# A change to a kernel

A Trainium2 kernel in raw Bass. Each change is traced through the code before it is run; then its result is given, and at the end why.

## The inputs

The reference program's inputs, by name, type and shape:

~~~text
L0_attn_hidden_states: float32 [1, 2048, 512]
L0_attn_q_w: float32 [512, 512]
L0_attn_q_b: float32 [512]
L0_attn_k_w: float32 [512, 512]
L0_attn_k_b: float32 [512]
L0_attn_v_w: float32 [512, 512]
L0_attn_v_b: float32 [512]
L0_attn_o_w: float32 [512, 512]
L0_attn_o_b: float32 [512]
L0_ffn_sw1: float32 [256, 512]
L0_ffn_swg: float32 [256, 512]
L0_ffn_sw2: float32 [512, 256]
L0_ffn_rw1: float32 [16, 256, 128]
L0_ffn_rwg: float32 [16, 256, 128]
L0_ffn_rw2: float32 [16, 128, 256]
L0_ffn_Wg: float32 [16, 512]
L0_ffn_Wdown: float32 [128, 512]
L0_ffn_Wup: float32 [512, 128]
L0_ffn_biases: float32 [16]
L1_attn_w_qkv: float32 [512, 1536]
L1_attn_w_out: float32 [512, 512]
L1_attn_q_gamma: float32 [32]
L1_attn_k_gamma: float32 [32]
L1_ffn_w_router: float32 [512]
L1_ffn_wq: float32 [512, 2048]
L1_ffn_bq: float32 [2048]
L1_ffn_wk: float32 [512, 1024]
L1_ffn_bk: float32 [1024]
L1_ffn_wv: float32 [512, 1024]
L1_ffn_bv: float32 [1024]
L1_ffn_wo: float32 [2048, 512]
L1_ffn_w_gate: float32 [512, 2048]
L1_ffn_w_up: float32 [512, 2048]
L1_ffn_w_down: float32 [2048, 512]
L1_ffn_ln1_w: float32 [512]
L1_ffn_ln2_w: float32 [512]
~~~

## The kernel

This version passes the check below. Parts that the changes do not touch are left out, as marked.

~~~python
from contextlib import ExitStack
import numpy as np
import concourse.bass as bass
from concourse import mybir
P = 128
F32 = mybir.dt.float32
F32R = mybir.dt.float32r
BF16 = mybir.dt.bfloat16
U32 = mybir.dt.uint32
I32 = mybir.dt.int32
ALU = mybir.AluOpType
ACT = mybir.ActivationFunctionType
AX = mybir.AxisListType.X
T = 2048
D = 512
NT = T // P
NC = D // P
TB = 512
NB = T // TB
BT = TB // P
BANK = 512
# ... lines 22 to 24 left out
H0, HD = 16, 32
# ... lines 26 to 28 left out
SEL = T // 8
NS = SEL // P
NHQ, NHK, HDF = 16, 8, 128
INTER = 2048
def raw(ap):
    return ap.bitcast(F32)
class Chain:
    def __init__(self, eng, sem):
        self.eng, self.sem, self.n = eng, sem, 0
# ... lines 38 to 41 left out
def mm3(pe, out, parts, start=True, stop=True, **kw):
    last = None
    for n, ((ah, al), (bh, bl)) in enumerate(parts):
        end = n == len(parts) - 1
        pe.matmul(out, ah, bh, start=start and n == 0, stop=False, **kw)
        pe.matmul(out, ah, bl, start=False, stop=False, **kw)
        last = pe.matmul(out, al, bh, start=False, stop=stop and end, **kw)
    return last
def mm32(pe, out, parts, start=True, stop=True, **kw):
    last = None
    for n, (a, b) in enumerate(parts):
        last = pe.matmul(out, a, b, start=start and n == 0, stop=stop and n == len(parts) - 1, **kw)
# ... lines 54 to 57 left out
    def sb(self, name, shape, dt=F32):
        return self.stack.enter_context(self.nc.sbuf_tensor(self.tag + name, shape, dt))
# ... lines 60 to 98 left out
class SplitWeights:
    def __init__(self, G, M, tag, jobs, cols=1024, ring=2, stage=None, first=0, held=0):
        self.ring, self.first, self.held = ring, first, held
        self.w_in = [G.sem(f"{tag}w_in{n}") for n in range(ring)]
        self.w_hi, self.w_lo = G.sem(tag + "w_hi"), G.sem(tag + "w_lo")
        self.pieces, self.upto = [], []
        for hi, lo, src in jobs:
            chunks, n = src.shape[1], src.shape[2]
            step = max(1, min(chunks, cols // n))
            for c in range(0, chunks, step):
                part = slice(c * n, (c + step) * n)
                self.pieces.append((hi[:, part], lo[:, part], src[:, c:c + step, :]))
            self.upto.append(len(self.pieces))
        self.stage = stage or M.sb(tag + "stage", [P, ring, max(p[0].shape[1] for p in self.pieces)])
    def at(self, n):
        return self.stage[:, (n + self.first) % self.ring, 0:self.pieces[n][0].shape[1]]
    def load(self, queue, first=0, end=None):
        for n in range(first, len(self.pieces) if end is None else end):
            src = self.pieces[n][2]
            if n >= self.ring:
                queue.wait_ge(self.w_lo, n - self.ring + 1)
            queue.dma_start(self.at(n).rearrange("p (c n) -> p c n", c=src.shape[1]), src
                            ).then_inc(self.w_in[n % self.ring], 16)
    def high(self, act, first=0, end=None):
        for n in range(first, len(self.pieces) if end is None else end):
            hi = self.pieces[n][0]
            if n >= self.held:
                act.wait_ge(self.w_in[n % self.ring], 16 * ((n - self.held) // self.ring + 1))
            act.activation(hi, self.at(n), ACT.Copy).then_inc(self.w_hi, 1)
    def low(self, dve, first=0, end=None):
        for n in range(first, len(self.pieces) if end is None else end):
            hi, lo = self.pieces[n][:2]
            dve.wait_ge(self.w_hi, n + 1)
            dve.tensor_tensor(lo, self.at(n), raw(hi), ALU.subtract).then_inc(self.w_lo, 1)
    def ready(self, pe, job):
        pe.wait_ge(self.w_lo, self.upto[job])
def stage_keys(nc, G, I, S, weights):
# ... lines 136 to 139 left out
    k_mm, v_mm, kx_ready, e_ready, r_ready = (G.sem("kv_" + n) for n in ("k_mm", "v_mm", "kx", "e", "r"))
# ... lines 141 to 144 left out
    G.wt_out = G.sem("kv_wtout")
# ... lines 146 to 151 left out
    with ExitStack() as stack:
        M = Memory(nc, stack, "kv_")
# ... lines 154 to 172 left out
        def x(t, c):
            cols = slice(t * P, (t + 1) * P)
            return xTh[:, c, cols], xTl[:, c, cols]
# ... lines 176 to 202 left out
            def transposes(t):
                pe.wait_ge(xn_ready, t + 1)
                if t >= 2:
                    pe.wait_ge(lo_ready, t - 1)
                for c in range(NC):
                    last = pe.transpose(pss[XT[t % 2]][:, c * P:(c + 1) * P],
                                        xn[:, t % RING, c * P:(c + 1) * P], G.ident[:, :])
                last.then_inc(xt_ready, 1)
# ... lines 211 to 268 left out
        def _(act):
# ... lines 270 to 279 left out
            def high(t):
                act.wait_ge(xt_ready, t + 1)
                act.activation(xTh[:, :, t * P:(t + 1) * P], turned(t), ACT.Copy).then_inc(hi_ready, 1)
# ... lines 283 to 346 left out
            def low(t):
                dve.wait_ge(hi_ready, t + 1)
                cols = slice(t * P, (t + 1) * P)
                dve.tensor_tensor(xTl[:, :, cols], turned(t), raw(xTh[:, :, cols]), ALU.subtract).then_inc(lo_ready, 1)
# ... lines 351 to 415 left out
        G.sum_of = sum_of
# ... lines 417 to 424 left out
def stage_experts(nc, G, I, S):
    xl_mm, xl_hi, xl_lo = (G.sem("ex_" + n) for n in ("xl_mm", "xl_hi", "xl_lo"))
    w_in, wb_in = ([G.sem(f"ex_{n}{k}") for k in range(2)] for n in ("w_in", "wb_in"))
    w_hi, w_lo, g_mm, u_mm, rw_done = (G.sem("ex_" + n) for n in ("w_hi", "w_lo", "g_mm", "u_mm", "rw"))
# ... lines 429 to 434 left out
    with ExitStack() as stack:
        M = Memory(nc, stack, "ex_")
# ... lines 437 to 447 left out
        G.acc = acc
# ... lines 449 to 454 left out
        def _(sp):
            def load(e, par, early):
                if not early:
                    sp.wait_ge(w_lo, e - 1)
                sp.dma_start(ws[:, par, :], I["ew"][bass.ds(e, 1), :, :].rearrange("a p n -> (a p) n")
                             ).then_inc(w_in[par], 16)
                if not early:
                    sp.wait_ge(rw_done, (e - 1) * U)
                sp.dma_start(wb[:, par, :], S.wscr[bass.ds(e, 1), :].rearrange("a n -> (a n)").partition_broadcast(P)
                             ).then_inc(wb_in[par], 16)
# ... lines 465 to 518 left out
        def _(act):
# ... lines 520 to 532 left out
            def high(i, k):
                n = i * 2 * U + k
                act.wait_ge(h_done, n + 1)
                wait(act, down_done, n - RING + 1)
                act.activation(hh[:, k % RING, :], h[:, k % RING, :], ACT.Copy).then_inc(hh_done, 1)
# ... lines 538 to 559 left out
            def low(i, k):
                n = i * 2 * U + k
                pool.wait_ge(hh_done, n + 1)
                wait(pool, down_done, n - RING + 1)
                pool.tensor_tensor(hl[:, k % RING, :], h[:, k % RING, :], raw(hh[:, k % RING, :]), ALU.subtract
                                   ).then_inc(hl_done, 1)
# ... lines 566 to 573 left out
        def _(dve):
# ... lines 575 to 580 left out
            for b in range(NB):
                cols = slice(b * TB, (b + 1) * TB)
                dve.wait_ge(xl_hi, b + 1)
                dve.tensor_tensor(xll[:, cols], acc[b][:, :], raw(xlh[:, cols]), ALU.subtract).then_inc(xl_lo, 1)
# ... lines 585 to 609 left out
def stage_attend0(nc, G, I):
    q_mm, e_done, r_done, qp_done, z_mm, zi_done, zs_mm, zs_sb, a_mm, at_done, link, b_in = (
        G.sem("at_" + n) for n in ("q_mm", "e", "r", "qp", "z_mm", "zi", "zs_mm", "zs_sb", "a_mm", "at", "link", "b_in"))
    n_done, nqb_done, qh_done, ql_done, kv_hi, kv_lo, pair_done, second_done = (
# ... lines 614 to 619 stand in the diff
        weights = SplitWeights(G, M, "o0s_", [
            (h[:, :], l[:, :], I[n + "T"].rearrange("(c p) n -> p c n", p=P))
            for n, (h, l) in (("sw1", G.sw["sw1"]), ("swg", G.sw["swg"]), ("o", (qh, ql)))], cols=D, ring=NC, stage=G.stage)
        shared = weights.upto[1]
        cuts = [0, shared // 2, shared, shared + 2, shared + 4]
        assert cuts[-1] == len(weights.pieces)
# ... lines 626 to 630 left out
        second4, second = M.sb("second4", [P, NC]), M.sb("second", [P, 1])
        ks64 = M.sb("ks64", [P, NC, 2 * HD])
        zi, zs = M.sb("zi", [P, TB]), M.sb("zs", [P, 2, TB])
        zh, zz = M.sb("zh", [P, TB], F32R), M.sb("zz", [P, 2, TB], F32R)
        block = stack.enter_context(nc.Block())
        UN = NB * NC
        def feature(n):
            return qph[:, n % NC, :], qpl[:, n % NC, :]
# ... lines 639 to 641 left out
        def _(sp):
            sp.dma_start(qb[:, :], I["q_b"]).then_inc(b_in, 16)
            weights.load(sp)
        @block.tensor
        def _(pe):
            def queries(b, groups):
                cols = slice(b * TB, (b + 1) * TB)
                for g in groups:
# ... lines 650 to 652 left out
                    mm3(pe, G.ps[4 + n % 2][:, :], [((qh[:, c * D + g * P:c * D + (g + 1) * P], ql[:, c * D + g * P:c * D + (g + 1) * P]),
                                                 (G.xTh[:, c, cols], G.xTl[:, c, cols])) for c in range(NC)]).then_inc(q_mm, 1)
# ... lines 655 to 712 left out
        def _(act):
# ... lines 714 to 718 left out
            def high(n):
                act.wait_ge(qp_done, n + 1)
                wait(act, a_mm, n - NC + 1)
                act.activation(feature(n)[0], G.X[:, n, :], ACT.Copy).then_inc(qh_done, 1)
# ... lines 723 to 818 left out
def stage_output0(nc, G, I, S):
    names = ("r", "t", "h", "hh", "hl", "ath", "atl", "o_mm", "x1")
# ... lines 821 to 827 stand in the diff
    RING = 4
    xn_stored = [G.sem(f"b_xn_stored{n}") for n in range(RING)]
    with ExitStack() as stack:
        M = Memory(nc, stack, "o0_")
        w = dict(G.sw, o=(G.wqh, G.wql))
        jobs = []
        for name, src, cols in (("sw2", "sw2T", 2 * D), ("up", "wupT", D)):
# ... lines 835 to 837 left out
        weights = SplitWeights(G, M, "o0w_", jobs, cols=D, ring=NC, stage=G.stage)
        QUERIES = weights.upto[1]
        PIECES = weights.upto[2]
# ... lines 841 to 852 left out
        def split(b, g):
            cols = slice(b * TB, (b + 1) * TB)
# ... lines 855 to 858 left out
        def halves_at(b, k):
            if b == 0:
# ... lines 861 to 867 stand in the diff
        def _(sp):
            weights.load(sp, 0, NC)
            sp.dma_start(wr[:, :], I["w_router"].partition_broadcast(P)).then_inc(wr_in, 16)
            sp.dma_start(ob[:, :], I["o_b"].partition_broadcast(P)).then_inc(b_in, 16)
# ... lines 872 to 878 left out
                sp.dma_start(S.r[t * P:(t + 1) * P, :], G.X[:, t, :]).then_inc(r_stored, 16)
# ... lines 880 to 886 stand in the diff
                if t >= 1:
                    store(t - 1)
                if 1 <= t < NT - 1:
# ... lines 890 to 899 stand in the diff
        @block.gpsimd
        def _(pool):
            pool.wait_ge(b_in, 16)
            def biased(t):
                pool.wait_ge(x_in[t % 2], 16 * (t // 2 + 1))
                pool.tensor_tensor(xr[:, t % 2, :], xr[:, t % 2, :], ob[:, :], ALU.add).then_inc(xb_done, 1)
# ... lines 906 to 944 left out
            def transposes(t):
                pe.wait_ge(xn_ready, t + 1)
                if t < 2:
                    pe.wait_ge(h_done, 3)
                wait(pe, lo_ready, t - 1)
                for c in range(NC):
                    last = pe.transpose(G.ps[6 + t % 2][:, c * P:(c + 1) * P], xn[:, t % RING, c * P:(c + 1) * P],
                                        G.ident[:, :])
                last.then_inc(xt_ready, 1)
# ... lines 954 to 976 left out
        def _(act):
# ... lines 978 to 983 left out
            def highs(n):
                b, half = n // 2, n % 2
                act.wait_ge(h_done, n + 1)
                wait(act, o_mm, (b - 1) * BT)
                act.activation(hsh[:, b % 2, half, :], r[n % 2], ACT.Copy).then_inc(hh_done, 1)
            def attended(b, groups):
                if groups:
                    act.wait_ge(u_mm, 4 * (b + 1))
                for g in groups:
                    act.activation(split(b, g)[0], G.X[:, b * NC + g, :], ACT.Copy).then_inc(ath_done, 1)
            def normal(t):
# ... lines 995 to 1000 left out
                    act.wait_ge(xn_stored[t % RING], 16 * (t // RING))
# ... lines 1002 to 1007 stand in the diff
                               ACT.Copy).then_inc(hi_ready, 1)
            rectified(0)
            rectified(1)
            attended(0, (0, 1))
            highs(0)
            attended(0, (2, 3))
            highs(1)
            rectified(2)
            weights.high(act, 0, QUERIES)
            highs(2)
            for t in range(NT):
                b, k = t // BT, t % BT
                if t >= 2:
# ... lines 1021 to 1038 stand in the diff
            def gated(n):
                dve.wait_ge(t_done, n + 1)
                dve.wait_ge(u_mm, 2 * n + 2)
                dve.tensor_tensor(r[n % 2], G.ps[gate_bank(n) + 1][:, :], r[n % 2], ALU.mult).then_inc(h_done, 1)
            def lows(n):
                b, half = n // 2, n % 2
                dve.wait_ge(hh_done, n + 1)
                dve.tensor_tensor(hsl[:, b % 2, half, :], r[n % 2], raw(hsh[:, b % 2, half, :]), ALU.subtract
                                  ).then_inc(hl_done, 1)
            def attended(b, groups):
                for g in groups:
                    dve.wait_ge(ath_done, b * NC + g + 1)
                    hi, lo = split(b, g)
                    dve.tensor_tensor(lo, G.X[:, b * NC + g, :], raw(hi), ALU.subtract).then_inc(atl_done, 1)
            def total(t):
                dve.wait_ge(o_mm, t + 1)
                dve.wait_ge(xb_done, t + 1)
# ... lines 1056 to 1063 left out
            def scales(t):
                s = slice(t % 2, t % 2 + 1)
# ... lines 1066 to 1070 left out
            def low(t):
                dve.wait_ge(hi_ready, t + 1)
# ... lines 1073 to 1078 stand in the diff
                dve.wait_ge(xn_ready, t + 1)
                wait(dve, sc_done, t)
# ... lines 1081 to 1084 left out
            attended(0, (0, 1))
# ... lines 1086 to 1092 left out
            for t in range(NT):
# ... lines 1094 to 1096 left out
                if t >= 2:
                    low(t - 2)
# ... lines 1099 to 1133 stand in the diff
        y, t1, t2 = (M.sb(n, [P, 2, D]) for n in ("y", "t1", "t2"))
# ... lines 1135 to 1140 stand in the diff
        def store_heads(queue, t, k):
            for part, turned in enumerate((yh, yl)):
                queue.dma_start(S.qk[k, part, :, t * P:(t + 1) * P].rearrange("(g p) t -> p g t", p=P),
                                raw(turned[:, t % 2, k, :, :])).then_inc(qk_out[t % 2], 16)
        block = stack.enter_context(nc.Block())
        @block.sync
        def _(sp):
            def first_pair(b):
                for k in range(2):
                    sp.wait_ge(qk_out[k], 64 * (2 * b + 2))
                cols = slice(b * TB, (b + 1) * TB)
                for dst, which in ((G.q0, 0), (G.k0, 1)):
                    for n, part in enumerate((0, which, 1 - which)):
                        sp.dma_start(raw(dst[n * HD:(n + 1) * HD, :, cols]),
                                     S.qk[which, part, 0:2 * HD, cols].rearrange("(h d) t -> d h t", h=2)
                                     ).then_inc(first_in, 16)
# ... lines 1157 to 1171 stand in the diff
                    store_heads(sp, t, k)
                if t == BT:
                    sp.wait_ge(score_sb, 1)
                    sp.dma_start(S.score.rearrange("(t p) -> t p", p=P), scores).then_inc(score_out, 16)
                if t in (0, 1):
                    store_values(t)
                if 3 <= t < NT - 1:
# ... lines 1179 to 1184 stand in the diff
        def _(pe):
            def x(t, c):
                cols = slice(t * P, (t + 1) * P)
                return G.xTh[:, c, cols], G.xTl[:, c, cols]
            def product(t, n, bank):
                return mm3(pe, G.ps[bank], [(x(t, c), (w[n][0][:, c * D:(c + 1) * D], w[n][1][:, c * D:(c + 1) * D]))
                                            for c in range(NC)])
            def transposes(t):
                for k in range(2):
                    pe.wait_ge(y_done, 2 * t + k + 1)
                    wait(pe, hl_done, 2 * (t - 1) + k + 1)
                    if t == 0 and k == 1:
                        pe.wait_ge(score_sb, 1)
                    for g in range(NC):
                        last = pe.transpose(G.ps[6 + k][:, g * P:(g + 1) * P], y[:, k, g * P:(g + 1) * P], G.ident[:, :])
                    last.then_inc(yt_mm, 1)
            def queries(t):
                if t >= 2:
                    pe.wait_ge(sum_done, 2 * (t - 2) + 1)
                    product(t, "q", 2 * (t % 2)).then_inc(q_mm, 1)
# ... lines 1205 to 1223 stand in the diff
                else:
                    product(t, "v", 4 + t % 2).then_inc(v_mm, 1)
            pe.transpose(G.ps[7][0:NT, 0:P], G.score[:, :], G.ident[:, :]).then_inc(score_mm, 1)
# ... lines 1227 to 1234 left out
            for t in range(3, NT):
                queries(t)
                keys(t)
                transposes(t - 1)
# ... lines 1239 to 1246 stand in the diff
                for k in range(2):
                    act.wait_ge(yt_mm, 2 * t + k + 1)
                    if t >= 2:
                        act.wait_ge(qk_out[t % 2], 64 * (t // 2))
                    act.activation(yh[:, t % 2, k, :, :], G.ps[6 + k].rearrange("p (g n) -> p g n", g=NC),
                                   ACT.Copy).then_inc(hh_done, 1)
            def squares(t, k):
                if k == 1:
                    act.wait_ge(k_mm, t + 1)
                elif t >= 2:
                    act.wait_ge(q_mm, t - 1)
                wait(act, ms_done, t)
                act.activation(sq[:, k, :], G.ps[2 * (t % 2) + k], ACT.Square).then_inc(sq_done, 1)
# ... lines 1260 to 1280 stand in the diff
            value(0)
            root(1)
            high(0)
# ... lines 1284 to 1287 left out
            high(1)
            for t in range(3, NT):
# ... lines 1290 to 1292 left out
                high(t - 1)
# ... lines 1294 to 1301 stand in the diff
        @block.gpsimd
        def _(pool):
            pool.wait_ge(tab_in, 48)
# ... lines 1305 to 1309 left out
            pool.memset(vs[:, :, :, HD:2 * HD], 1.0).then_inc(ones_done, 1)
            for t in range(NT):
                pool.wait_ge(rs_done, t + 1)
                for k in range(2):
                    pool.wait_ge(sum_done, 2 * t + k + 1)
                    wait(pool, yt_mm, 2 * (t - 1) + k + 1)
                    pool.tensor_tensor(y[:, k, :].rearrange("p (h d) -> p h d", h=H0),
                                       t2[:, k, :].rearrange("p (h d) -> p h d", h=H0),
                                       rs[:, t % 2, k, :].unsqueeze(2).to_broadcast([P, H0, HD]), ALU.mult).then_inc(y_done, 1)
                if t == NT // 2:
# ... lines 1320 to 1329 stand in the diff
                    dve.tensor_tensor(yl[:, t % 2, k, :, :], G.ps[6 + k].rearrange("p (g n) -> p g n", g=NC),
                                      raw(yh[:, t % 2, k, :, :]), ALU.subtract).then_inc(hl_done, 1)
            def means(t):
                dve.wait_ge(sq_done, 2 * (t + 1))
                chain.done(dve.reduce_sum(ms[:, :, :], sq[:, :, :].rearrange("p k (h d) -> p k h d", h=H0), axis=AX))
# ... lines 1335 to 1340 left out
            def turned(t, k):
# ... lines 1342 to 1346 left out
                dve.tensor_tensor(t1[:, k, :].rearrange("p (h d) -> p h d", h=H0), q4,
                                  tab[:, k, 0, t, :].unsqueeze(1).to_broadcast([P, H0, HD]), ALU.mult)
                for m in range(2):
                    sin = tab[:, k, 1, t, m * half:(m + 1) * half].unsqueeze(1).to_broadcast([P, H0, half])
                    last = dve.tensor_tensor(r4[:, :, m * half:(m + 1) * half],
                                             q4[:, :, (1 - m) * half:(2 - m) * half], sin, ALU.mult)
# ... lines 1353 to 1363 stand in the diff
                turned(t, 0)
# ... lines 1365 to 1369 left out
class Plan:
    def __init__(self, b):
# ... lines 1372 to 1376 left out
        for qt in range(q0, q1):
            first = max(0, qt - back)
# ... lines 1379 to 1391 left out
def stage_attend1(nc, G, I, S):
# ... lines 1393 to 1403 left out
    q_in, k_in, v_in = ([G.sem(f"l1_{n}{k}") for k in range(2)] for n in ("q_in", "k_in", "v_in"))
# ... lines 1405 to 1407 left out
    w_in, w_hi, w_lo, on, ohi = (G.sem("l1_" + n) for n in ("w_in", "w_hi", "w_lo", "on", "ohi"))
    first_in, far_ones = G.sem("l1_first_in"), G.sem("l1_far_ones")
# ... lines 1410 to 1412 left out
    PR = 4
# ... lines 1414 to 1428 stand in the diff
        count, rank, sel = M.sb("count", [P, NT, 3]), M.sb("rank", [P, NT]), M.sb("sel", [P, NT], BF16)
        place, numi, ordi = M.sb("place", [P, NT]), M.sb("numi", [P, NT], I32), M.sb("ordi", [P, SEL], I32)
        order, before = M.sb("order", [P, SEL]), M.sb("before", [P, P])
# ... lines 1432 to 1438 stand in the diff
            par, b = (u // NB) % 2, u % NB
            pair = i * 2 + u // NB
            return par, b, pair * KEYS + keys_before[b], pair * CHUNKS + chunks_before[b], pair * NB + b
        @block.sync
        def _(sp):
            def load(pair, par, early):
                if not early:
                    sp.wait_ge(av_mm, (pair - 1) * KEYS)
                rows = bass.ds(pair * 2 * HD, 2 * HD)
                for dst, which, sem in ((q, 0, q_in[par]), (k, 1, k_in[par])):
                    for n, part in enumerate((0, which, 1 - which)):
                        sp.dma_start(raw(dst[par][n * HD:(n + 1) * HD, :, :]),
                                     S.qk[which, part, rows, :].rearrange("(h d) t -> d h t", h=2)).then_inc(sem, 16)
                load_values(pair, par)
# ... lines 1453 to 1464 left out
            for n in range(2):
                sp.wait_ge(G.qk_out[n], 64 * NT // 2)
                sp.wait_ge(G.v_out[n], 16 * NT // 2)
# ... lines 1468 to 1692 left out
        def _(act):
# ... lines 1694 to 1712 left out
            def rows(i, n):
                u, kind, h = sequence[n][:3]
                if kind == "rows":
                    par, b, _, _, no = unit(i, u)
                    act.wait_ge(mr_mm, no + 1)
                    for h in range(2):
                        act.activation(q[par][K3:KM, h, b * TB:(b + 1) * TB], G.ps[5 + n % MB][h * HD:h * HD + 2, :],
                                       ACT.Copy).then_inc(mr_sb, 1)
            for at in due(0, -1, False):
                rows(*at)
            def body(i, first, last):
                for u in range(2 * NB):
                    for j in range(0, len(plans[u % NB].keys), 2):
# ... lines 1726 to 1733 left out
                        if last and u == 2 * NB - 1 and j == len(plans[u % NB].keys) - 2:
                            for g in range(NC):
                                act.wait_ge(on, g + 1)
                                act.activation(G.out_oh[:, g, :], G.out_o[:, g, :], ACT.Copy).then_inc(ohi, 1)
                        if last and u == NB + 1 and j < 4:
# ... lines 1739 to 1741 left out
                            act.activation(G.out_wh[:, half], wraw[:, j:j + 2, :].rearrange("p c n -> p (c n)"),
                                           ACT.Copy).then_inc(w_hi, 1)
                if last:
                    output(i, 2 * NB - 1)
            looped(act, PAIRS // 2, body)
# ... lines 1747 to 1754 stand in the diff
            dve.tensor_copy(edges[:, 0:P], G.upper[:, :]).then_inc(kones, 1)
            dve.wait_ge(kones, 1)
            def reduce(i, n):
# ... lines 1758 to 1765 left out
                if diag or edge:
                    dve.memset(carry[:, n % 4, :], 0.0)
                    masked = edges[:, BANK + P - width:BANK + P] if diag else edges[:, 0:width]
                    dve.tensor_tensor_reduce(cutoff[:, n % 4, 0:width], G.ps[5 + n % MB][:, 0:width], masked, 1.0, NEG,
                                             ALU.add, ALU.max, mx[:, h, m, c:c + 1]).then_inc(a_red, 1)
                else:
                    dve.reduce_max(mx[:, h, m, c:c + 1], G.ps[5 + n % MB][:, 0:width], axis=AX).then_inc(a_red, 1)
                if chunks_upto[n] == (u // NB) * CHUNKS + chunks_before[u % NB] + plans[u % NB].chunks:
                    negate(i, u)
            def negate(i, u):
# ... lines 1776 to 1778 left out
                dve.tensor_reduce(nm[:, :, :], mx[:, :, :, 0:pieces], AX, ALU.max, negate=True).then_inc(nm_done, 1)
# ... lines 1780 to 1782 left out
                dve.tensor_copy(rows[:, :, :, 0:1], nm[:, :, :].unsqueeze(3)).then_inc(mh_done, 1)
                dve.wait_ge(mh_done, no + 1)
                dve.tensor_tensor(rows[:, :, :, 1:2], nm[:, :, :].unsqueeze(3), raw(rows[:, :, :, 0:1]),
                                  ALU.subtract).then_inc(m_done, 1)
# ... lines 1787 to 1863 left out
        self.ring, self.ring32 = G.ring, G.ring32
# ... lines 1865 to 1869 left out
        self.b_in = G.sem("ro_b_in")
# ... lines 1871 to 1897 left out
def stage_output1(nc, G, I, S, R, out):
    ohi, olo, on, o_mm, res, link = (G.sem("o1_" + n) for n in ("hi", "lo", "on", "mm", "res", "link"))
# ... lines 1900 to 1905 left out
    with ExitStack() as stack:
        M = Memory(nc, stack, "o1_")
# ... lines 1908 to 1962 left out
        def _(act):
            def high(b, g):
                act.wait_ge(on, (b - 1) * NC + g + 1)
                if b >= 3:
                    act.wait_ge(o_mm, (b - 1) * BT)
                act.activation(oh[b][:, g, :], o[b][:, g, :], ACT.Copy).then_inc(ohi, 1)
# ... lines 1969 to 1985 left out
            def low(b, g):
                dve.wait_ge(ohi, (b - 1) * NC + g + 1)
                dve.tensor_tensor(ol[b][:, g, :], o[b][:, g, :], raw(oh[b][:, g, :]), ALU.subtract).then_inc(olo, 1)
# ... lines 1989 to 2029 left out
def stage_routed(nc, G, I, R, out):
    names = ("tab_mm", "tab", "qk_mm", "turn", "y", "hTh", "hTl", "vwh", "vwl", "v_mm", "v", "link")
    tab_mm, tab_done, qk_mm, turn_done, y_done, hTh_done, hTl_done, vwh_done, vwl_done, v_mm, v_done, link = (
# ... lines 2033 to 2051 left out
    with ExitStack() as stack:
        M = Memory(nc, stack, "ro_")
# ... lines 2054 to 2071 left out
        t1, cosT, sinT = M.sb("t1", [P, 3, SEL]), M.sb("cosT", [P, SEL]), M.sb("sinT", [P, SEL])
        pr, pt = M.sb("pr", [P, 3, 3 * P]), M.sb("pt", [P, 2, 3 * P])
        M.sb("room", [P, (z_at + 16 * KB - nc.sbuf_base) // 4])
        nm, ssum, rsum = (M.sb(n, [P, 3, NS]) for n in ("nm", "ssum", "rsum"))
# ... lines 2076 to 2107 left out
        def _(sp):
# ... lines 2109 to 2111 left out
            for w, name in ((1, "w_up"), (0, "w_gate")):
# ... lines 2113 to 2116 left out
                part = WA[:, w * NC * INTER:(w + 1) * NC * INTER].rearrange("p (c n) -> p c n", c=NC)
# ... lines 2118 to 2125 left out
        def _(pool):
# ... lines 2127 to 2130 left out
            def value_low(p):
                whole, hi, low = value_piece(p)
                pool.wait_ge(vwh_done, p + 1)
                pool.tensor_tensor(low, whole, raw(hi), ALU.subtract).then_inc(vwl_done, 1)
# ... lines 2135 to 2166 left out
        def _(pe):
            def product(n):
                w, _, h = head(n)
                wait(pe, turn_done, n - 3)
                for c in range(NC):
                    last = pe.matmul(G.ps[n % 4][:, 0:SEL], w[:, c, h * HDF:(h + 1) * HDF], hT[:, c, :], start=c == 0, stop=c == NC - 1)
                last.then_inc(qk_mm, 1)
# ... lines 2174 to 2399 left out
        def _(dve):
            chain = Chain(dve, link)
            def turned(n):
                _, dst, _ = head(n)
                part = G.ps[n % 4][:, 0:SEL]
# ... lines 2405 to 2479 left out
            def product(j):
                m = j % NS
                dve.wait_ge(sig_done, j + 1)
                dve.scalar_tensor_tensor(sig[:, j % 2, :], G.ps[2 * (j % 3)], R.rs[:, m:m + 1], sig[:, j % 2, :], ALU.mult, ALU.mult
                                         ).then_inc(sg_done, 1)
                dve.wait_ge(sg_done, j + 1)
                dve.wait_ge(gu_mm, 2 * j + 2)
                wait(dve, mt_mm, j - 1)
                dve.scalar_tensor_tensor(mt[:, j % 2, :], G.ps[2 * (j % 3) + 1], R.rs[:, m:m + 1], sig[:, j % 2, :], ALU.mult, ALU.mult
                                         ).then_inc(m_done, 1)
# ... lines 2490 to 2526 left out
class Globals:
    def __init__(self, nc, stack):
        self.nc, self.stack = nc, stack
        M = Memory(nc, stack)
        self.banks = stack.enter_context(nc.psum_tensor("banks", [P, 8, BANK], F32))
        self.ps = [self.banks[:, i, :] for i in range(8)]
# ... lines 2533 to 2541 left out
        self.sems = []
    def sem(self, name):
        self.sems.append(self.nc.alloc_semaphore(name=name))
# ... lines 2545 to 2554 stand in the diff
        G = Globals(nc, stack)
        stage_constants(nc, G)
        with ExitStack() as features:
# ... lines 2558 to 2562 left out
            with ExitStack() as keys:
# ... lines 2564 to 2568 left out
                weights = SplitWeights(G, MK, "kv_", [
                    (G.kvw[n][0], G.kvw[n][1], I[src].rearrange("(c p) n -> p c n", p=P))
                    for n, src in (("k", "kT"), ("v", "vT"), ("g", "wgT"), ("d", "wdT"))], ring=4)
# ... lines 2572 to 2579 stand in the diff
                G.qw = ML.far("qw", [P, 2, NC * D], F32R)
                G.qw_at = nc.sbuf_top
                G.stage = ML.far("stage", [P, NC, D])
# ... lines 2583 to 2604 stand in the diff
            G.out_o = nc.alloc_sbuf_tensor_at("out_o", [P, NC, TB], F32, offset=k0_at)
            G.out_z = nc.alloc_sbuf_tensor_at("out_z", [P, NC, TB], F32, offset=k0_at + half)
            G.out_ol = nc.alloc_sbuf_tensor_at("out_ol", [P, NC, TB], F32R, offset=k0_at)
            G.out_oh = nc.alloc_sbuf_tensor_at("out_oh", [P, NC, TB], F32R, offset=G.stage_at)
            G.k0_at = k0_at
# ... lines 2610 to 2615 stand in the diff
            later.close()
# ... lines 2617 to 2670 left out
~~~

## The check

Each version is built for the chip and then run in the instruction-level simulator with its race detector on. The run must end, and the outputs must be finite and agree with the reference within bounds. A version can fail by a data race, a semaphore race, a deadlock, NaN or inf, wrong values, a read of memory that it has not written, or a refusal by the build. The simulator fills memory that was never written with NaN and refuses most reads of bytes that still belong to an earlier tile. The race detector takes semaphore waits and drains, with what follows from them, as order. Queue order serves between TensorE's matmuls and transposes, except in the row-tile case below; on another engine it does not order a compute instruction's write after an earlier compute instruction's read, whatever the distance. It also counts as data races, when nothing orders them, two engines on one PSUM bank and 32-partition quadrant, reads included; two matmuls from different row tiles of one tiling mode into one bank and quadrant; and two Pool instructions in which different Q7 cores both read or both write the same 16 partitions, the cores being counted from each operand's start partition. A wait on an engine's compute instruction covers its earlier compute instructions. Most reads of SBUF or PSUM bytes last written under another tensor's name are refused, padding included.

## Change 1, to the kernel above

~~~diff
--- before.py
+++ after.py
@@ -614,6 +614,7 @@
         G.sem("at_" + n) for n in ("n", "nqb", "qh", "ql", "kv_hi", "kv_lo", "pair", "second"))
     G.u_mm = G.sem("o0_u_mm")
     acc_hi, acc_lo = G.sem("at_acc_hi"), G.sem("at_acc_lo")
+    G.clear_semaphores()
     with ExitStack() as stack:
         M = Memory(nc, stack, "at_")
         qh, ql = G.wqh, G.wql
@@ -821,7 +822,8 @@
     r_done, t_done, h_done, hh_done, hl_done, ath_done, atl_done, o_mm, x1_done = (G.sem("o0_" + n) for n in names)
     u_mm = G.u_mm
     x_in = [G.sem(f"o0_x_in{n}") for n in range(2)]
-    xb_done, b_in, q_mm, k_in = (G.sem("o0_" + n) for n in ("xb", "b_in", "q_mm", "k_in"))
+    xb_done, b_in, q_mm, kh_done, kl_done = (G.sem("o0_" + n) for n in ("xb", "b_in", "q_mm", "kh", "kl"))
+    k_in = [G.sem(f"o0_k_in{c}") for c in range(NC)]
     var_ready, sd_ready, rstd_ready, xn_ready, xt_ready, hi_ready, lo_ready, res_ready, link = (
         G.sem("b_" + n) for n in ("var", "sd", "rstd", "xn", "xt", "hi", "lo", "res", "link"))
     wr_in, sc_done, r_stored = (G.sem("b_" + n) for n in ("wr_in", "sc", "r_stored"))
@@ -861,7 +863,7 @@
                 return [3] if k == 0 else []
             return [2 * (b + 1) + k] if b + 1 < NB and k < 2 else []
         def groups_at(b, k):
-            return ((), (0,), (1, 2), (3,))[k] if b + 1 < NB else ()
+            return ((0, 1), (2,), (3,), ())[k] if b + 1 < NB else ()
         def pieces_at(b, k):
             return [(QUERIES, QUERIES + 1), (QUERIES + 2,), (QUERIES + 3,), ()][k] if b == NB - 1 else ()
         @block.sync
@@ -880,7 +882,7 @@
             def key_weights(c):
                 n = PIECES + c
                 sp.wait_ge(weights.w_lo, n - NC + 1)
-                sp.dma_start(G.stage[:, n % NC, :], I["w_qkv"][c * P:(c + 1) * P, D:2 * D]).then_inc(k_in, 16)
+                sp.dma_start(G.stage[:, n % NC, :], I["w_qkv"][c * P:(c + 1) * P, D:2 * D]).then_inc(k_in[c], 16)
             load_x(0)
             load_x(1)
             for t in range(NT):
@@ -890,10 +892,12 @@
                     load_x(t + 1)
                 if t == 1:
                     weights.load(sp, NC, None)
-            for c in range(NC):
-                key_weights(c)
+                if t >= NT - 2:
+                    for c in ((0, 1, 2), (3,))[t - NT + 2]:
+                        key_weights(c)
+            sp.wait_ge(o_mm, NT)
+            sp.dma_start(G.vraw[:, :, :], I["w_qkv"][:, 2 * D:3 * D].rearrange("(c p) n -> p c n", p=P)).then_inc(G.vraw_in, 16)
             store(NT - 1)
-            sp.wait_ge(k_in, 16 * NC)
             sp.wait_ge(r_stored, NT * 16)
             for n in range(RING):
                 sp.wait_ge(xn_stored[n], 16 * len(range(n, NT, RING)))
@@ -1002,6 +1006,11 @@
                 act.wait_ge(rstd_ready, t + 1)
                 act.activation(xn[:, t % RING, :], G.X[:, t, :], ACT.Identity, bias=shift[:, t % 2:t % 2 + 1],
                                scale=rstd[:, t % 2:t % 2 + 1]).then_inc(xn_ready, 1)
+            def key_high(c):
+                act.wait_ge(k_in[c], 16)
+                if c == 0:
+                    act.wait_ge(o_mm, NT)
+                act.activation(G.acch[:, c * D:(c + 1) * D], G.stage[:, (PIECES + c) % NC, :], ACT.Copy).then_inc(kh_done, 1)
             def high(t):
                 act.wait_ge(xt_ready, t + 1)
                 act.activation(G.xTh[:, :, t * P:(t + 1) * P], G.ps[6 + t % 2].rearrange("p (c n) -> p c n", c=NC),
@@ -1021,18 +1030,17 @@
                     high(t - 2)
                 for n in halves_at(b, k):
                     rectified(n)
-                if k == BT - 1:
-                    attended(b + 1, groups_at(b, k))
                 normal(t)
                 for n in halves_at(b, k):
                     highs(n)
                 for n in pieces_at(b, k):
                     act.wait_ge(u_mm, 4 * NB)
                     weights.high(act, n, n + 1)
-                if k < BT - 1:
-                    attended(b + 1, groups_at(b, k))
+                attended(b + 1, groups_at(b, k))
             high(NT - 2)
             high(NT - 1)
+            for c in range(NC):
+                key_high(c)
         @block.vector
         def _(dve):
             chain = Chain(dve, link)
@@ -1073,6 +1081,11 @@
                 cols = slice(t * P, (t + 1) * P)
                 dve.tensor_tensor(G.xTl[:, :, cols], G.ps[6 + t % 2].rearrange("p (c n) -> p c n", c=NC),
                                   raw(G.xTh[:, :, cols]), ALU.subtract).then_inc(lo_ready, 1)
+            def key_low(c):
+                dve.wait_ge(kh_done, c + 1)
+                part = slice(c * D, (c + 1) * D)
+                dve.tensor_tensor(G.accl[:, part], G.stage[:, (PIECES + c) % NC, :], raw(G.acch[:, part]), ALU.subtract
+                                  ).then_inc(kl_done, 1)
             def score(t):
                 if t == 0:
                     dve.wait_ge(wr_in, 16)
@@ -1099,35 +1112,35 @@
                 for n in halves_at(b, k):
                     gated(n)
                 scales(t)
-                if k == BT - 1:
-                    attended(b + 1, groups_at(b, k))
                 if t >= 1:
                     score(t - 1)
                 for n in halves_at(b, k):
                     lows(n)
                 for n in pieces_at(b, k):
                     weights.low(dve, n, n + 1)
-                if k < BT - 1:
-                    attended(b + 1, groups_at(b, k))
+                attended(b + 1, groups_at(b, k))
             low(NT - 2)
             low(NT - 1)
+            for c in range(NC):
+                key_low(c)
             score(NT - 1)
+            dve.wait_ge(kl_done, NC)
             dve.wait_ge(sc_done, NT)
 def stage_qkv(nc, G, I, S):
     names = ("q_mm", "k_mm", "v_mm", "sq", "ms", "sd", "rs", "sum", "t2", "y", "yt_mm", "hh", "hl", "v_sb", "link", "tables", "ones")
     q_mm, k_mm, v_mm, sq_done, ms_done, sd_done, rs_done, sum_done, t2_done, y_done, yt_mm, hh_done, hl_done, v_sb, link, tables, ones_done = (
         G.sem("qkv_" + n) for n in names)
-    tab_in, first_in, score_mm, score_sb, score_out = (
-        G.sem("qkv_" + n) for n in ("tab_in", "first_in", "score_mm", "score_sb", "score_out"))
+    tab_in, first_in, score_mm, score_sb, score_out, vwh_done, vwl_done = (
+        G.sem("qkv_" + n) for n in ("tab_in", "first_in", "score_mm", "score_sb", "score_out", "vwh", "vwl"))
     qk_out, v_out = ([G.lasting_sem(f"qkv_{n}{k}") for k in range(2)] for n in ("qk_out", "v_out"))
     G.qk_out, G.v_out = qk_out, v_out
+    G.clear_semaphores()
     with ExitStack() as stack:
         M = Memory(nc, stack, "qkv_")
-        w = {n: (M.sb(n + "h", [P, NC * D], F32R), M.sb(n + "l", [P, NC * D], F32R)) for n in "kv"}
+        assert nc.sbuf_base == G.acch_at
+        M.sb("room", [P, 4, NC * D], F32R)
+        w = {"k": (G.acch, G.accl), "v": (G.wql, G.wqh)}
         w["q"] = G.qw[:, 0, :], G.qw[:, 1, :]
-        weights = SplitWeights(G, M, "qkvw_", [
-            (w[n][0][:, :], w[n][1][:, :], I["w_qkv"][:, k * D:(k + 1) * D].rearrange("(c p) n -> p c n", p=P))
-            for k, n in ((1, "k"), (2, "v"))], cols=D, ring=NC, stage=G.stage, first=2 + 1 + NC, held=NC)
         tab = M.sb("tab", [P, 2, 2, NT, HD])
         sq = M.sb("sq", [P, 2, D])
         ms, sd, rs = M.sb("ms", [P, 2, H0]), M.sb("sd", [P, 2, H0]), M.sb("rs", [P, 2, 2, H0])
@@ -1135,6 +1148,7 @@
         yh, yl = M.sb("yh", [P, 2, 2, NC, P], F32R), M.sb("yl", [P, 2, 2, NC, P], F32R)
         vs = M.sb("vs", [P, 2, H0, 2 * HD])
         scores = G.kvb[0:NT, 0, :]
+        vbuf = [vs[:, t % 2, :, :] for t in range(NT - 1)] + [t1[:, :, :].rearrange("p k (h d) -> p (k h) d", d=2 * HD)]
         gam = t2[:, 0, 0:4 * HD]
         gam4 = gam.rearrange("p (k m d) -> p k m d", k=2, m=2)
         cs = [t1[:, m, :].rearrange("p (t d) -> p t d", d=HD) for m in range(2)]
@@ -1157,15 +1171,13 @@
             def store_values(t):
                 sp.wait_ge(v_sb, t + 1)
                 sp.dma_start(S.v[:, :, t, :].rearrange("r p n -> p r n"),
-                             vs[:, t % 2, :, :].rearrange("p (r h) n -> p r (h n)", h=2)).then_inc(v_out[t % 2], 16)
+                             vbuf[t].rearrange("p (r h) n -> p r (h n)", h=2)).then_inc(v_out[t % 2], 16)
             for k, n in enumerate(("cos32", "sin32")):
                 sp.dma_start(cs[k], I[n].rearrange("(t p) d -> p t d", p=P)).then_inc(tab_in, 16)
             sp.dma_start(gam, I["gammas"].partition_broadcast(P)).then_inc(tab_in, 16)
-            weights.load(sp, NC, None)
             for t in range(NT):
                 if t == NT - 1:
                     store_values(t - 1)
-                    store_values(t)
                 for k in range(2 if t < NT - 1 else 1):
                     if k == 0:
                         sp.wait_ge(hl_done, 2 * (t + 1) - (t == NT - 1))
@@ -1179,6 +1191,7 @@
                     store_values(t - 1)
                 if t % BT == 1 and t > BT:
                     first_pair(t // BT - 1)
+            store_values(NT - 1)
             sp.wait_ge(first_in, 96 * (NB - 1))
             sp.wait_ge(score_out, 16)
         @block.tensor
@@ -1205,19 +1218,12 @@
             def keys(t):
                 if t >= 2:
                     pe.wait_ge(sum_done, 2 * (t - 2) + 2)
-                if t == 0:
-                    for c in range(NC):
-                        pe.wait_ge(weights.w_lo, c + 1)
-                        last = mm3(pe, G.ps[1], [(x(0, c), (w["k"][0][:, c * D:(c + 1) * D], w["k"][1][:, c * D:(c + 1) * D]))],
-                                   start=c == 0, stop=c == NC - 1)
-                    last.then_inc(k_mm, 1)
-                else:
-                    product(t, "k", 2 * (t % 2) + 1).then_inc(k_mm, 1)
+                product(t, "k", 2 * (t % 2) + 1).then_inc(k_mm, 1)
             def values(t):
                 wait(pe, v_sb, t - 1)
                 if t == 0:
                     for c in range(NC):
-                        pe.wait_ge(weights.w_lo, NC + c + 1)
+                        pe.wait_ge(vwl_done, c + 1)
                         last = mm3(pe, G.ps[4], [(x(0, c), (w["v"][0][:, c * D:(c + 1) * D], w["v"][1][:, c * D:(c + 1) * D]))],
                                    start=c == 0, stop=c == NC - 1)
                     last.then_inc(v_mm, 1)
@@ -1239,8 +1245,8 @@
                 if t >= 4:
                     values(t - 2)
             values(NT - 2)
+            transposes(NT - 1)
             values(NT - 1)
-            transposes(NT - 1)
         @block.scalar
         def _(act):
             def high(t):
@@ -1260,21 +1266,26 @@
             def root(t):
                 act.wait_ge(ms_done, t + 1)
                 act.activation(sd[:, :, :], ms[:, :, :], ACT.Sqrt).then_inc(sd_done, 1)
+            def value_high(c):
+                act.activation(G.wql[:, c * D:(c + 1) * D], G.vraw[:, c, :], ACT.Copy).then_inc(vwh_done, 1)
             def value(t):
                 act.wait_ge(v_mm, t + 1)
-                if t >= 2:
+                if t == NT - 1:
+                    act.wait_ge(ones_done, 3)
+                elif t >= 2:
                     act.wait_ge(v_out[t % 2], 16 * (t // 2))
-                act.activation(vs[:, t % 2, :, 0:HD], G.ps[4 + t % 2].rearrange("p (h d) -> p h d", h=H0),
+                act.activation(vbuf[t][:, :, 0:HD], G.ps[4 + t % 2].rearrange("p (h d) -> p h d", h=H0),
                                ACT.Copy).then_inc(v_sb, 1)
-            weights.high(act, 0, NC)
             act.wait_ge(score_mm, 1)
             act.activation(scores, G.ps[7][0:NT, 0:P], ACT.Copy).then_inc(score_sb, 1)
+            act.wait_ge(G.vraw_in, 16)
+            for c in range(2):
+                value_high(c)
             squares(0, 0)
-            weights.high(act, NC, NC + 2)
             squares(0, 1)
-            weights.high(act, NC + 2, NC + 3)
             root(0)
-            weights.high(act, NC + 3, 2 * NC)
+            for c in range(2, NC):
+                value_high(c)
             squares(1, 0)
             squares(1, 1)
             act.wait_ge(ones_done, 1)
@@ -1294,8 +1305,8 @@
                 if t >= 4:
                     value(t - 2)
             value(NT - 2)
+            high(NT - 1)
             value(NT - 1)
-            high(NT - 1)
             act.wait_ge(hh_done, 2 * NT)
             act.wait_ge(hl_done, 2 * NT)
             store_heads(act, NT - 1, 1)
@@ -1320,10 +1331,10 @@
                     pool.wait_ge(y_done, 2 * (t + 1))
                     pool.memset(raw(G.k0[3 * HD:3 * HD + 2, :, :]), 1.0).then_inc(ones_done, 1)
                     pool.wait_ge(ones_done, 2)
+            pool.memset(vbuf[NT - 1][:, :, HD:2 * HD], 1.0).then_inc(ones_done, 1)
         @block.vector
         def _(dve):
             chain = Chain(dve, link)
-            weights.low(dve, 0, NC + 2)
             def low(t):
                 for k in range(2):
                     dve.wait_ge(hh_done, 2 * t + k + 1)
@@ -1353,11 +1364,17 @@
                 last.then_inc(t2_done, 1)
                 dve.wait_ge(t2_done, 2 * t + k + 1)
                 dve.tensor_tensor(t2[:, k, :], t2[:, k, :], t1[:, k, :], ALU.add).then_inc(sum_done, 1)
+            def value_low(c):
+                part = slice(c * D, (c + 1) * D)
+                dve.wait_ge(vwh_done, c + 1)
+                dve.tensor_tensor(G.wqh[:, part], G.vraw[:, c, :], raw(G.wql[:, part]), ALU.subtract).then_inc(vwl_done, 1)
+            for c in range(2):
+                value_low(c)
             means(0)
-            weights.low(dve, NC + 2, NC + 3)
+            for c in range(2, NC):
+                value_low(c)
             dve.wait_ge(tables, 2)
             turned(0, 0)
-            weights.low(dve, NC + 3, 2 * NC)
             inverses(0)
             turned(0, 1)
             for t in range(1, NT):
@@ -1414,15 +1431,18 @@
     LEAD = 37
     PLACES, PICKS = 4, 8
     MB = 3
+    G.clear_semaphores()
     with ExitStack() as stack:
         M = Memory(nc, stack, "l1_")
+        edges, cutoff, carry = M.sb("edges", [P, BANK + P]), G.stage, M.sb("carry", [P, 4, 1])
+        mx, nm = M.sb("mx", [P, 2, BT, 3]), M.sb("nm", [P, 2, BT])
+        mrow = M.sb("mrow", [P, BT, 2 * HD], F32R)
+        M.sb("aligned", [P, 4])
         q, k = [G.q0, M.sb("q", [P, 2, T], F32R)], [G.k0, M.sb("k", [P, 2, T], F32R)]
         v0_at = nc.sbuf_base
         v = [M.sb(f"v{par}", [P, NT, 2, 2 * HD]) for par in range(2)]
         wraw = nc.alloc_sbuf_tensor_at("l1_wraw", [P, NC, D], F32, offset=v0_at)
         pt = nc.alloc_sbuf_tensor_at("l1_pt", [P, PR, 2, TB], F32, offset=G.qw_at)
-        mx, nm = M.sb("mx", [P, 2, BT, 3]), M.sb("nm", [P, 2, BT])
-        mrow = M.sb("mrow", [P, BT, 2 * HD], F32R)
         ob = M.sb("ob", [P, 2, TB])
         dn = M.sb("dn", [P, 2 * H0 * TB // P])
         sr, junk, same = G.out_o1[:, :, :].rearrange("p g n -> p (g n)"), M.sb("junk", [P, 2, T], BF16), M.sb("same", [P, 2, P])
@@ -1432,7 +1452,6 @@
         onehot, number = junk[:, :, :].rearrange("p a (b n) -> p (a b) n", n=SEL), M.sb("number", [P, NT, 2], BF16)
         onesb, parti = M.sb("onesb", [P, P], BF16), M.sb("parti", [P, NT], I32)
         picked = M.sb("picked", [P, NS, 2])
-        edges, cutoff, carry = M.sb("edges", [P, BANK + P]), G.stage, M.sb("carry", [P, 4, 1])
         turn = M.sb("turn", [P, 2])
         block = stack.enter_context(nc.Block())
         def unit(i, u):
@@ -1747,8 +1766,6 @@
         @block.vector
         def _(dve):
             chain = Chain(dve, link)
-            for n in range(2):
-                dve.wait_ge(G.v_out[n], 16 * NT // 2)
             dve.memset(edges[:, P:BANK], 0.0)
             dve.memset(mx[:, :, :, :], NEG)
             dve.tensor_copy(edges[:, BANK:BANK + P], G.lower[:, :])
@@ -2545,10 +2562,11 @@
         return self.sems[-1]
     def lasting_sem(self, name):
         return self.nc.alloc_semaphore(name=name)
-    def give_back_semaphores(self):
-        self.nc.clear_and_free_semaphores(self.sems)
-        self.nc.all_engine_barrier()
-        self.sems = []
+    def set_aside_semaphores(self):
+        self.ended, self.sems = self.sems, []
+    def clear_semaphores(self):
+        self.nc.clear_and_free_semaphores(self.ended)
+        self.ended = []
 def program(nc, I, out):
     S = Scratch(nc)
     with ExitStack() as stack:
@@ -2572,8 +2590,12 @@
                 stage_keys(nc, G, I, S, weights)
             with ExitStack() as tokens:
                 MX = Memory(nc, tokens)
+                G.acch_at = nc.sbuf_base
                 G.acch, G.accl = MX.sb("acch", [P, T], F32R), MX.sb("accl", [P, T], F32R)
+                wqh_at = nc.sbuf_base
                 G.wqh, G.wql = MX.sb("wqh", [P, NC * D], F32R), MX.sb("wql", [P, NC * D], F32R)
+                G.vraw = nc.alloc_sbuf_tensor_at("vraw", [P, NC, D], F32, offset=wqh_at)
+                G.vraw_in = G.lasting_sem("vraw_in")
                 stage_experts(nc, G, I, S)
                 latent.close()
                 G.X = MX.sb("tokens", [P, NT, D])
@@ -2583,22 +2605,21 @@
                 G.stage_at = nc.sbuf_top
                 G.sw = {n: tuple(G.qw[:, part, k * NC * HID:(k + 1) * NC * HID] for part in range(2))
                         for k, n in enumerate(("sw1", "swg"))}
+                G.set_aside_semaphores()
                 stage_attend0(nc, G, I)
                 stage_output0(nc, G, I, S)
-                G.give_back_semaphores()
+                G.set_aside_semaphores()
             G.q0 = ML.far("q0", [P, 2, T], F32R)
             q0_at = nc.sbuf_top
             G.k0 = ML.far("k0", [P, 2, T], F32R)
             k0_at = nc.sbuf_top
             stage_qkv(nc, G, I, S)
-        G.give_back_semaphores()
         with ExitStack() as routed:
             WA_at = nc.sbuf_base
             G.WA = Memory(nc, routed).sb("WA", [P, NC * (NHQ + 2 * NHK) * HDF])
             G.WAr = nc.alloc_sbuf_tensor_at("WAr", [P, NC * (NHQ + 2 * NHK) * HDF], F32R, offset=WA_at)
             G.out_o1_at = nc.sbuf_base
             G.out_o1 = Memory(nc, routed).sb("out_o1", [P, NC, TB])
-            G.wqkv_in = G.sem("wqkv_in")
             half = NC * D * 4
             G.out_wh = nc.alloc_sbuf_tensor_at("out_wh", [P, NC * D], F32R, offset=q0_at)
             G.out_wl = nc.alloc_sbuf_tensor_at("out_wl", [P, NC * D], F32R, offset=q0_at + half)
@@ -2610,6 +2631,8 @@
             G.ring, G.ring32 = ([nc.alloc_sbuf_tensor_at(f"ring{tag}_{n}", [P, NC, BANK], dt, offset=at)
                                  for n, at in enumerate((k0_at + half, G.stage_at, k0_at, q0_at + half))]
                                 for tag, dt in (("r", F32R), ("f", F32)))
+            G.set_aside_semaphores()
+            G.wqkv_in = G.sem("wqkv_in")
             stage_attend1(nc, G, I, S)
             R = Routed(G, Memory(nc, routed))
             stage_output1(nc, G, I, S, R, out)
~~~

### Trace

1. Hunks, in order.
- attend0: `G.clear_semaphores()` after the named sems, before `SplitWeights(G, M, "o0s_", ...)`.
- output0 sems: `kh_done`, `kl_done` added, and `k_in` becomes four.
- `groups_at` moves `attended` one trip earlier.
- output0 SP: `key_weights` runs at t=14 (c=0,1,2) and t=15 (c=3). A load of `G.vraw` over wqh's bytes follows, and the `k_in` wait goes.
- output0 ACT and DVE: `key_high` and `key_low` write acch and accl from `G.stage`.
- qkv: a `room` tensor is added, w["k"] becomes acch/accl, w["v"] becomes (wql, wqh). The old SplitWeights goes, `value_high`/`value_low` come in, and `vbuf[15]` is t1. The tail order changes.
- attend1: clear added; edges, carry, mx, nm and mrow move to the front; the DVE `v_out` waits go.
- Globals and program: `give_back_semaphores` (clear, then `all_engine_barrier`) splits into set-aside and clear, with no barrier.

2. Key staging. PIECES = QUERIES+4, since `pieces_at` covers QUERIES..QUERIES+3. c=0 waits w_lo >= PIECES-3, met by piece QUERIES (t=12). c=2 waits for QUERIES+2 (t=13). c=3 waits w_lo >= PIECES, from DVE's t=14, while SP is at t=15. These DVE trips do not need the key loads, so no cycle shows. A w_lo value implies that ACT's read of the slot is over, because DVE waited on w_hi.

3. `key_high(0)` waits `k_in[0]` and `o_mm >= NT`. PE's earlier reads of acch are covered by o_mm, a wait on a matmul covering earlier ones. `key_low` waits `kh_done`, so accl inherits that order. Chunk c is 512 columns and 4*512 = 2048 = T. F32R is read through `raw`, and both inputs start at partition 0. `dve.wait_ge(kl_done, NC)` ends the stage.

4. vraw. Shape [P,4,512] fp32 is 8192 bytes, exactly wqh. The DMA waits `o_mm, NT`, after the o-weight matmuls. It may outlive the stage, but `vraw_in` is a `lasting_sem`, so no clear touches it, and ACT waits for 16 in qkv. `value_high(c)` reads vraw chunk c and writes wql. `value_low(c)` waits `vwh_done >= c+1`, reads vraw chunk c and writes the same addresses as wqh. Later chunks remain under vraw's name, and chunk c is read afterwards only as wqh. w["v"] = (wql, wqh) is high, low: correct. PE waits `vwl_done >= c+1` per chunk.

5. `room`: 4*2048*4 = 32 KiB, equal to acch, accl, wqh and wql (8 KiB each), starting at `G.acch_at` by the assert. It keeps tab and the rest off them and is never read. `product(0,"k",1)` needs no wait because the key halves finished in the previous stage.

6. ACT and DVE at the qkv start. ACT: score copy, vraw wait, highs 0 and 1, squares (0,0) and (0,1), root(0), highs 2 and 3. DVE: lows 0 and 1, means(0), lows 2 and 3. root(0) needs ms_done 1 from means(0), which needs two squares, already ahead. No cycle.

7. `vbuf[15]`. t1 [P,2,512] viewed as [P,16,64]. Is t1 still read when Pool writes it? Pool's last trip waited `sum_done >= 32`, which is the final add reading t1. Then the memset makes ones_done 3, ACT waits for 3 and fills columns 0..31. SP waits v_sb 16 and stores. v_out[1] still gets eight increments (128), as attend1's SP expects. PE: transposes(15), then values(15), matching ACT's high(15), value(15). values(15) waits v_sb 14, met earlier. No stall.

8. `groups_at`: at b=0,k=0 ACT waits u_mm >= 8, which is halves up to n=3, the half `halves_at` gives there. At b=1,k=0 ACT waits u_mm >= 12, i.e. half 5, though `halves_at(1,0)` is [4]. Can PE issue half 5 without ACT's next trip? Its bank plan and order are in left-out lines; normal(4) and high(2) already ran before the wait. No cycle can be shown.

9. attend1 layout. WA is 64 KiB and out_o1 8 KiB. The tensors of the front block add up to 2560+16+96+32+1024+16 = 3744 bytes. If features holds 64 KiB below acch, edges lands in accl, whose PE reads ended with qkv, not in vs, which DMAs may still read. That fits dropping DVE's `v_out` wait. SP still waits for qk_out and v_out before the pair loads. Writers of the tensors further on are left out.

10. The clears. Formerly a clear was followed by `self.nc.all_engine_barrier()` before any reuse. Now order must come from allocating a stage's sems before the freeing clear and from a block standing between clear and reuse. In qkv every `G.sem` stands above the clear, and the SplitWeights that followed was removed. In attend1 the visible sems stand above it also, and `wqkv_in` is taken after set-aside and before the clear.

11. In attend0 the named sems precede the clear, but below it stands `weights = SplitWeights(G, M, "o0s_", ..., ring=NC, ...)`. Its constructor runs `G.sem(f"{tag}w_in{n}")` four times, then w_hi and w_lo: six allocations after `clear_and_free_semaphores(self.ended)` has returned the keys and experts numbers. If any of the six takes a freed number, the clear is an instruction on one engine, and nothing printed orders it before the other engines' use. SP opens with the qb DMA and `weights.load(sp)`, whose first four pieces have no wait and increment w_in[0..3]; ACT waits on w_in 16. The Trainium skill's overview says that engines run in parallel and synchronize only through semaphores. A late clear could wipe a count, and even a harmless timing leaves the clear unordered with the wait.

12. Does something close it? No barrier is written between the clear and the block's first instructions. Which numbers the allocator returns first, and whether a block's entry synchronizes, is not printed. If numbers come from never-used ones first, the six are clean. The removed barrier, and the care taken in the other two stages, suggest that reuse after a free is live. Sems taken in output0 reuse freed numbers too, but attend0's whole block stands between.

13. Weighing. The data paths (vraw over wqh, t1 as vbuf, key halves in acch) close by `vraw_in`, `sum_done` and `o_mm`. The open point is the six SplitWeights semaphores in attend0, allocated after an unbarriered clear, and it is met early in attend0. The forecast is a semaphore race, conditional on the allocator reusing freed numbers; otherwise a pass, with vraw's in-place split the riskiest access, closed by `dve.wait_ge(vwh_done, c + 1)`.

Verdict before the run: it fails with a semaphore race (chance of passing: 42 in 100).

### Result

The version failed with a semaphore race.

~~~text
SemaphoreRace: SP (I-3148) increments semaphore 100:o0s_w_in0 from 0 to 16 but is not ordered after Pool (I-3141), which cleared it: on hardware the increment may land before that and be discarded.
~~~

## Trying a fix

Step 11 found this fault: `o0s_w_in0`, number 100, is allocated by `SplitWeights` after the clear has freed it, and SP's increment I-3148 has no order after Pool's clear I-3141. One cure is to let the allocations precede the freeing; placing the clear just above attend0's block covers all its setup.

~~~diff
--- before.py
+++ after.py
@@ -615,5 +615,4 @@
     G.u_mm = G.sem("o0_u_mm")
     acc_hi, acc_lo = G.sem("at_acc_hi"), G.sem("at_acc_lo")
-    G.clear_semaphores()
     with ExitStack() as stack:
         M = Memory(nc, stack, "at_")
@@ -634,4 +633,5 @@
         zi, zs = M.sb("zi", [P, TB]), M.sb("zs", [P, 2, TB])
         zh, zz = M.sb("zh", [P, TB], F32R), M.sb("zz", [P, 2, TB], F32R)
+        G.clear_semaphores()
         block = stack.enter_context(nc.Block())
         UN = NB * NC
~~~

All six semaphores of `o0s_` now take numbers that are still distinct from those being cleared, so attend0 uses no freshly freed number. Output0 may reuse them, with attend0's whole block in between. Six more numbers are live before the free, which likely fits. The larger risk is a second fault that this early message hid, in the half order of `groups_at`, the qkv tail or attend1's layout. Chance of passing: 77 in 100.

The patched version passed the check.

The run confirms that with the clear below the `SplitWeights` constructor the race is gone and no second fault shows; the patched version was not run on a chip. The patch cures the fault: it adds no barrier and gives up no printed part of the change. Whether output0 reuses freed numbers is not printed; if it does, the pass bears out that this is safe only as far as the check reaches. The printed lines show no allocation after the clear in `stage_qkv` or `stage_attend1`.

## Why change 1 failed

The deciding rule comes from the message: an increment on a cleared semaphore must be ordered after the clear. The Trainium skill's big-picture page adds that engines run in parallel and synchronize only through semaphores. Before the change, `self.nc.all_engine_barrier()` after each clear gave that order. A chip could be harmed: if the increment is discarded, ACT's wait for 16 on `w_in` likely never ends (not run).

The trace in hindsight. The forecast was right, and step 11 decided it. Step 12's doubt, whether the allocator hands out freed numbers and whether something orders the block's start, is settled by the message.

Step 1 is false in one detail: `groups_at` "moves `attended` one trip earlier". Groups 0, 2 and 3 move one trip, but group 1 moves two, from k=2 to k=0. It does not touch the fault.

Step 8 stayed open on PE's left-out order; the patched version ran to its end, so no deadlock lies there. Step 9 supposed 64 KiB below `acch`; the pass shows no fault in that layout, but does not confirm the figure. Step 12's remark that `stage_output0` semaphores reuse freed numbers was a guess, and the pass does not show whether they do.

To carry over. When a barrier after a semaphore clear-and-free is removed, list every semaphore allocated after the clear, helper constructors such as `SplitWeights` included, and check that its first increment is ordered after the clear.
